# A change to a kernel

A Trainium2 kernel in raw Bass. Each change is traced through the code before it is run; then its result is given, and at the end why.

## The inputs

The reference program's inputs, by name, type and shape:

~~~text
x: float32 [12500, 96]
src: int32 [200000]
dst: int32 [200000]
edge_attr_32: float32 [200000, 32]
L1_gnn_W1_msg: float32 [96, 96]
L1_gnn_W1_edge: float32 [32, 96]
L1_gnn_W1_root: float32 [96, 96]
L1_gnn_b1: float32 [96]
L1_gnn_W2_msg: float32 [96, 96]
L1_gnn_W2_edge: float32 [32, 96]
L1_gnn_W2_root: float32 [96, 96]
L1_gnn_b2: float32 [96]
~~~

## The kernel

This version passes the check below.

~~~python
from contextlib import ExitStack
import numpy as np
import concourse.bass as bass
from concourse import mybir
F32 = mybir.dt.float32
BF16 = mybir.dt.bfloat16
I32 = mybir.dt.int32
U32 = mybir.dt.uint32
ALU = mybir.AluOpType
ACT = mybir.ActivationFunctionType
P = 128
N, D = 12500, 96
E, DE = 200000, 32
BATCHES = E // P
REST = E - P * BATCHES
COLS = BATCHES + 1
UNIT = 11
UNITS = BATCHES // UNIT
PAIRS = UNITS // 2
GROUPS = (4, 4, 3)
G = len(GROUPS)
TILES = -(-N // P)
LEFT = N - (TILES - 1) * P
CHUNK = 7
CHUNKS = TILES // CHUNK
NPAD = P * TILES
X = D + 2
WIDE = NPAD + P
BIG = float(np.finfo(np.float32).max)
EPS = 1e-5
SLOPE = 0.01
ROUNDS = 4
ARENA = 10112
BANK = 512
PREP_START = 3
PREP_ALL = 17
PREP_MAX = 23
assert UNIT * UNITS == BATCHES and UNITS % 2 == 0 and CHUNK * CHUNKS == TILES and CHUNKS % 2 == 0
assert sum(GROUPS) == UNIT and (G * 2) % 2 == 0 and REST == 64
def known(q):
    return isinstance(q, int)
def after(q, n):
    return q >= n if known(q) else True
def pipeline(engine, body, lag):
    first = 2 + lag + (2 + lag) % 2
    pairs = (CHUNKS - first - 1) // 2
    for k in range(first):
        body(k, k % 2)
    with engine.Fori(0, pairs) as i:
        for s in range(2):
            body(i * 2 + (first + s), s)
    for k in range(first + 2 * pairs, CHUNKS + lag):
        body(k, k % 2)
def has(k, lag):
    return 0 <= k - lag < CHUNKS if known(k) else True
def gnn(nc, x, srcs, cur, prev, nxt, eat, wm1, we1, wr1, b1, wm2, we2, wr2, b2, out):
    with ExitStack() as ctx:
        def sb(name, shape, dt=F32):
            return ctx.enter_context(nc.sbuf_tensor(name, shape, dt))
        def sem(name):
            return ctx.enter_context(nc.semaphore(name))
        def sems(name, of, slots=0):
            one = (lambda n: [sem(f"{n}_slot{s}") for s in range(slots)]) if slots else sem
            return {k: one(f"{name}_{k}") for k in of}
        tables = [nc.dram_tensor(f"table{r}", (NPAD, D), F32).ap() for r in range(ROUNDS)]
        comp = sb("comp", [X, WIDE])
        xs = sb("xs", [P, TILES * D])
        root = sb("root", [P, TILES * D])
        part = [root[:, k * COLS:(k + 1) * COLS] for k in range(6)]
        cur_i, prev_i, next_i = (part[k].bitcast(I32) for k in range(3))
        hi_i, relf = prev_i, part[1]
        node1, startf, endf = part[3:6]
        src_sb = sb("src_sb", [P, COLS], I32)
        meta = sb("meta", [P, UNITS, 4, UNIT], BF16)
        meta_t = sb("meta_t", [P, 4])
        start_b = sb("start_b", [P, COLS], BF16)
        base = sb("base", [1, COLS], I32)
        node_base = sb("node_base", [1, TILES], I32)
        base_f = sb("base_f", [1, TILES])
        idx_u = sb("idx_u", [P, 2, UNIT], U32)
        meta_u = sb("meta_u", [P, 2, 2, UNIT])
        bit_u = sb("bit_u", [P, 2, UNIT], BF16)
        rows_u = sb("rows_u", [P, 2, UNIT, X])
        idx_t = sb("idx_t", [P, 1], U32)
        bit_t = sb("bit_t", [P, 1], BF16)
        cont_t = sb("cont_t", [P, 1], BF16)
        rows_t = sb("rows_t", [P, X])
        arena = sb("arena", [P, ARENA])
        def carve(at, shape, dt=F32, parts=P):
            n = int(np.prod(shape[1:]))
            w = n if dt == F32 else n // 2
            v = arena[0:parts, at:at + w]
            v = v if dt == F32 else v.bitcast(dt)
            names = "abcd"[:len(shape) - 1]
            if len(names) > 1:
                v = v.rearrange(f"p ({' '.join(names)}) -> p {' '.join(names)}",
                                **{c: m for c, m in zip(names, shape[1:])})
            return v, at + w
        hot_u, at = carve(0, [P, 2, UNIT, P])
        hot_t, at = carve(at, [P, P])
        eat_u, at = carve(at, [DE, 2, UNIT * P], parts=DE)
        eat_t, at = carve(at, [DE, REST], parts=DE)
        run_g, at2 = carve(at, [D, 2, 4 * P], parts=D)
        flag_g, at2 = carve(at2, [D, 2, 4 * P], parts=D)
        runT_g, at2 = carve(at2, [P, 2, 4, D])
        tile_u, at3 = carve(at, [P, 2, UNIT, TILES], BF16)
        tile_t, at3 = carve(at3, [P, TILES], BF16)
        assert max(at2, at3) <= ARENA
        win_c, at = carve(0, [P, 2, CHUNK, X])
        spread_c, at = carve(at, [P, 2, CHUNK, P])
        hbuf, at = carve(at, [P, 2, CHUNK, D])
        nout, at = carve(at, [P, 2, CHUNK, D])
        hT, at = carve(at, [D + 1, 2, CHUNK * P], parts=D + 1)
        tmp, at = carve(at, [P, CHUNK, D])
        win_f, at = carve(at, [X, 2, CHUNK, P], parts=X)
        assert at <= ARENA
        scale = sb("scale", [P, TILES])
        rel_c = sb("rel_c", [P, 2, CHUNK])
        node_rel = sb("node_rel", [P, TILES])
        tile_at = sb("tile_at", [P, TILES])
        stats = sb("stats", [P, 2, CHUNK, 6])
        mv = sb("mv", [P, 2, CHUNK, 2])
        std = sb("std", [P, 2, CHUNK])
        rstd = sb("rstd", [P, 2, CHUNK])
        nbias = sb("nbias", [P, 2, CHUNK])
        eps = sb("eps", [P, 1])
        ident = sb("ident", [P, P])
        ident_b = sb("ident_b", [P, P], BF16)
        upto_b = sb("upto_b", [P, P], BF16)
        ones_b = sb("ones_b", [P, 1], BF16)
        iota_0 = sb("iota_0", [P, P])
        iota_1 = sb("iota_1", [P, P])
        iota_b = sb("iota_b", [P, TILES], BF16)
        wcat = sb("wcat", [D + 1, 2, 2 * D])
        we = sb("we", [DE, 2, D])
        ps = ctx.enter_context(nc.psum_tensor("ps", [P, 8 * BANK], F32))
        WIN, ROWS, FLAG, RUNT, COUNT = 0, 2 * BANK, 4 * BANK, 6 * BANK, 2 * BANK
        TRANS, PROD = 2 * BANK, 4 * BANK
        SPREAD = {0: 4 * BANK, 1: 0, 2: 0, 3: 4 * BANK}
        LAG_A2 = {0: 1, 1: 0, 2: 0, 3: 1}
        LAG_C = {1: 2, 2: 2}
        LAGS = {0: 1, 1: 3, 2: 3, 3: 1}
        POOL_HOTS = {0: 4, 1: 7, 2: 5, 3: 4}
        rounds, sums, maxima, projected = range(ROUNDS), (0, 1), (2, 3), (1, 2)
        s_dst, s_next, s_src, s_w, s_tail = sem("dst_in"), sem("next_dst_in"), sem("src_in"), sem("weights_in"), sem("tail_in")
        s_x = sems("x_in", range(CHUNKS // 2))
        const, xpad = sem("constants_made"), sem("x_padding_made")
        pool_go, dve_go = sem("pool_goes_on"), sem("dve_goes_on")
        prep, dveinit, cleared = sem("prep_steps"), sem("dve_init"), sem("comp_cleared")
        ranked = sem("ranks_in_psum")
        idx_ready, meta_ready = sems("idx_ready", rounds), sems("meta_ready", rounds)
        landed = {r: [[sem(f"rows_landed_{r}_slot{s}_group{b}") for b in range(G)] for s in range(2)] for r in rounds}
        tail_idx = sem("tail_idx_ready")
        tail_rows = sems("tail_rows_landed", rounds)
        eat_in = sems("edge_features_in", maxima, 2)
        hot_ready, picked, folded = sems("onehots_ready", rounds), sems("window_ready", rounds), sems("window_in_comp", rounds)
        tile_ready, counted = sem("tile_onehots_ready"), sem("segments_counted")
        count_steps = sem("count_steps")
        rows_ps, flags_ps, flags_sb = sems("rows_in_psum", maxima), sems("flags_in_psum", maxima), sems("flags_in_sbuf", maxima)
        scanned, runT_ps, runT_sb = sems("scanned", maxima), sems("running_transposed", maxima), sems("running_in_sbuf", maxima)
        wins = sems("windows_copied", rounds)
        win_ps, win_sb = sems("windows_transposed", rounds), sems("windows_in_sbuf", rounds)
        spread_1h, spread_ps = sems("spread_onehots_of_pool", rounds), sems("nodes_in_psum", rounds)
        spread_1h_dve = sems("spread_onehots_of_dve", [r for r in rounds if POOL_HOTS[r] < CHUNK])
        rel_ready, stepA = sems("node_rel_ready", rounds), sems("node_steps", rounds)
        stats_done, aggr_done, std_done = (sems(n, (0, 1)) for n in ("stats_done", "aggr_done", "std_done"))
        rstd_done, nbias_done, normed = (sems(n, (0, 1)) for n in ("rstd_done", "nbias_done", "normed"))
        ht_ps, ht_sb = sems("transposed", projected), sems("transposes_copied", projected)
        prod, root_sb = sems("products_ready", projected), sems("root_ready", projected)
        out_sb = sems("table_rows_ready", projected)
        tstored = sems("table_stored", rounds, 2)
        out_stored = sem("output_stored")
        STEPS = {0: 4, 1: 2, 2: 2, 3: 3}
        READ = {0: 3, 1: 1, 2: 1, 3: 1}
        def table_view(t, q):
            return t[bass.ds(q * (CHUNK * P), CHUNK * P), :].rearrange("(t p) d -> p t d", p=P)
        def chunk(buffer, q):
            return buffer[:, bass.ds(q * (CHUNK * D), CHUNK * D)].rearrange("p (t d) -> p t d", t=CHUNK)
        def groups(unit_slot):
            first = 0
            for b, n in enumerate(GROUPS):
                yield b, n, first, (G * unit_slot + b) % 2
                first += n
        def unit_pairs(engine, body):
            body(0, True, False)
            with engine.Fori(1, PAIRS - 1) as i:
                body(i, False, False)
            body(PAIRS - 1, False, True)
        def numbers(engine, ap):
            return nc.values_load_multi_w_load_instructions(
                ap, engines=[engine], min_val=0, max_val=NPAD,
                skip_runtime_bounds_check_because="ranks are below the count of nodes")[1]
        block = ctx.enter_context(nc.Block())
        @block.sync
        def _(sp):
            sp.wait_ge(xpad, 1)
            def load_x(g):
                t0, t1 = 2 * CHUNK * g, min(2 * CHUNK * (g + 1), TILES - 1)
                sp.dma_start(xs[:, t0 * D:t1 * D].rearrange("p (t d) -> p t d", d=D),
                             x[t0 * P:t1 * P, :].rearrange("(t p) d -> p t d", p=P)).then_inc(s_x[g], 16)
                if t1 == TILES - 1:
                    sp.dma_start(xs[0:LEFT, t1 * D:], x[t1 * P:N, :]).then_inc(s_x[g], 16)
            for g in range(3):
                load_x(g)
            for q in range(CHUNKS):
                sp.wait_ge(normed[0], q + 1)
                sp.dma_start(table_view(tables[0], q), hbuf[:, q % 2]).then_inc(tstored[0][q % 2], 16)
                if q % 2 == 0 and 3 + q // 2 < CHUNKS // 2:
                    load_x(3 + q // 2)
                elif q == 8:
                    sp.dma_start(src_sb[:, :], srcs).then_inc(s_src, 16)
                elif q == 9:
                    sp.dma_start(cur_i, cur).then_inc(s_dst, 16)
                elif q == 10:
                    sp.dma_start(prev_i, prev).then_inc(s_dst, 16)
            sp.dma_start(next_i, nxt).then_inc(s_next, 16)
            for r in (0, 1, 2):
                with sp.Fori(0, CHUNKS // 2) as i:
                    for s in range(2):
                        if r == 0:
                            sp.wait_ge(stepA[0], (i * 2 + s) * STEPS[0] + READ[0])
                        else:
                            sp.wait_ge(out_sb[r], i * 2 + (s + 1))
                        sp.dma_start(table_view(tables[r + 1], i * 2 + s), nout[:, s]).then_inc(tstored[r + 1][s], 16)
            with sp.Fori(0, CHUNKS - 1) as q:
                sp.wait_ge(stepA[3], q * STEPS[3] + STEPS[3])
                sp.dma_start(table_view(out, q), chunk(xs, q)).then_inc(out_stored, 16)
            sp.wait_ge(stepA[3], CHUNKS * STEPS[3])
            t0 = TILES - CHUNK
            sp.dma_start(out[t0 * P:(TILES - 1) * P, :].rearrange("(t p) d -> p t d", p=P),
                         xs[:, t0 * D:(TILES - 1) * D].rearrange("p (t d) -> p t d", d=D)).then_inc(out_stored, 16)
            sp.dma_start(out[(TILES - 1) * P:N, :], xs[0:LEFT, (TILES - 1) * D:]).then_inc(out_stored, 16)
            sp.wait_ge(out_stored, 16 * (CHUNKS + 1))
        @block.gpsimd
        def _(pool):
            pool.memset(ident[:], 0.0).then_inc(const, 1)
            pool.memset(ident_b[:], 0.0).then_inc(const, 1)
            pool.memset(upto_b[:], 1.0).then_inc(const, 1)
            pool.memset(ones_b[:], 1.0).then_inc(const, 1)
            pool.wait_ge(const, 4)
            for eye in (ident, ident_b):
                pool.affine_select(out=eye[:], in_=eye[:], compare_op=ALU.not_equal, fill=1.0, base=0,
                                   pattern=[[-1, P]], channel_multiplier=1).then_inc(const, 1)
            pool.affine_select(out=upto_b[:], in_=upto_b[:], compare_op=ALU.is_ge, fill=0.0, base=0,
                               pattern=[[1, P]], channel_multiplier=-1).then_inc(const, 1)
            pool.wait_ge(const, 7)
            pool.affine_select(out=upto_b[:], in_=upto_b[:], compare_op=ALU.is_gt, fill=0.0, base=0,
                               pattern=[[0, P]], channel_multiplier=1).then_inc(const, 1)
            for to, w, step, first in ((iota_0, P, 1, 0), (iota_1, P, 1, 1), (iota_b, TILES, 1, 0), (tile_at, TILES, P, 0)):
                pool.iota(to[:], pattern=[[step, w]], base=first, channel_multiplier=0,
                          allow_small_or_imprecise_dtypes=True).then_inc(const, 1)
            pool.memset(comp[:], 0.0).then_inc(cleared, 1)
            def gather(r, to, idx):
                return pool.indirect_dma_start(to, None, tables[r][:, :], bass.IndirectOffsetOnAxis(idx, 0))
            for r in range(ROUNDS):
                for s in range(2):
                    pool.wait_ge(tstored[r][s], 16 * (CHUNKS // 2))
                used = picked[r] if r in sums else rows_ps[r]
                def pair(i, first, last):
                    for s in range(2):
                        pool.wait_ge(idx_ready[r], i * 2 + (s + 1))
                        if not first:
                            pool.wait_ge(used, (i - 1) * (2 * G) + G * (s + 1))
                        pool.sem_inc(pool_go, 1)
                        for b, n, first_batch, _ in groups(s):
                            for c in range(first_batch, first_batch + n):
                                gather(r, rows_u[:, s, c, 0:D], idx_u[:, s, c:c + 1]).then_inc(landed[r][s][b], 16)
                unit_pairs(pool, pair)
                if r == 0:
                    pool.wait_ge(tail_idx, 1)
                gather(r, rows_t[0:REST, 0:D], idx_t[0:REST, :]).then_inc(tail_rows[r], 16)
                pool.wait_ge(folded[r], COLS)
                def spread(k, s):
                    if not has(k, 0):
                        return
                    pool.wait_ge(rel_ready[r], k + 1)
                    if after(k, 2):
                        pool.wait_ge(spread_ps[r], k - 1)
                    pool.sem_inc(pool_go, 1)
                    for j in range(POOL_HOTS[r]):
                        pool.tensor_scalar(spread_c[:, s, j, :], iota_1[:, :], rel_c[:, s, j:j + 1],
                                           None, ALU.is_equal).then_inc(spread_1h[r], 1)
                pipeline(pool, spread, 0)
        @block.scalar
        def _(act):
            act.wait_ge(dveinit, 1)
            for k, (wm, wr, b, wed) in enumerate(((wm1, wr1, b1, we1), (wm2, wr2, b2, we2))):
                act.dma_start(wcat[0:D, k, 0:D], wm).then_inc(s_w, 16)
                act.dma_start(wcat[0:D, k, D:2 * D], wr).then_inc(s_w, 16)
                act.dma_start(wcat[D:D + 1, k, D:2 * D], b.rearrange("(a d) -> a d", a=1)).then_inc(s_w, 16)
                act.dma_start(we[:, k, :], wed).then_inc(s_w, 16)
            def deviation(k, q, s):
                act.wait_ge(aggr_done[k], q * CHUNK + CHUNK)
                if after(q, 2):
                    act.wait_ge(rstd_done[k], q - 1)
                act.activation(std[:, s], mv[:, s, :, 1], ACT.Sqrt, bias=eps[:, 0:1]).then_inc(std_done[k], 1)
            def norm(k, q, s):
                act.wait_ge(nbias_done[k], q + 1)
                if after(q, 2):
                    if k == 0:
                        act.wait_ge(tstored[0][s], (q // 2) * 16)
                    else:
                        act.wait_ge(ht_ps[1], q - 1)
                for j in range(CHUNK):
                    m = act.activation(hbuf[:, s, j, :], xs[:, bass.ds(q * (CHUNK * D) + j * D, D)], ACT.Relu,
                                       bias=nbias[:, s, j:j + 1], scale=rstd[:, s, j:j + 1])
                m.then_inc(normed[k], 1)
            for q in range(CHUNKS + 1):
                if q < CHUNKS:
                    deviation(0, q, q % 2)
                if q:
                    norm(0, q - 1, (q - 1) % 2)
            act.wait_ge(s_src, 16)
            act.copy(idx_t[0:REST, :], src_sb[0:REST, BATCHES:COLS]).then_inc(tail_idx, 1)
            for r in range(ROUNDS):
                def stage_idx(u, s):
                    act.copy(idx_u[:, s, :], src_sb[:, bass.ds(u * UNIT, UNIT)]).then_inc(idx_ready[r], 1)
                def stage_meta(u, s, again):
                    at = bass.ds(u, 1)
                    if again:
                        act.wait_ge(hot_ready[r], (u - 1) * UNIT)
                        act.wait_ge(picked[r] if r in sums else rows_ps[r], (u - 1) * G)
                        if r == 0:
                            act.wait_ge(counted, u - 1)
                    if r == 0:
                        act.copy(meta_u[:, s], meta[:, at, 0:2, :]).then_inc(meta_ready[r], 1)
                        act.copy(bit_u[:, s], start_b[:, bass.ds(u * UNIT, UNIT)]).then_inc(meta_ready[r], 1)
                        act.copy(rows_u[:, s, :, D + 1], node1[:, bass.ds(u * UNIT, UNIT)]).then_inc(meta_ready[r], 1)
                    elif r == 1:
                        act.copy(meta_u[:, s, 0, :], meta[:, at, 0, :]).then_inc(meta_ready[r], 1)
                    else:
                        act.copy(meta_u[:, s, 0, :], meta[:, at, 2, :]).then_inc(meta_ready[r], 1)
                        act.copy(bit_u[:, s], meta[:, at, 3, :]).then_inc(meta_ready[r], 1)
                        act.dma_start(eat_u[:, s], eat[:, bass.ds(u * (UNIT * P), UNIT * P)]).then_inc(eat_in[r][s], 16)
                stage_idx(0, 0)
                stage_idx(1, 1)
                if r in (0, 2):
                    act.wait_ge(prep, PREP_MAX if r else PREP_ALL)
                for s in range(2):
                    act.wait_ge(tstored[r][s], 16 * (CHUNKS // 2))
                stage_meta(0, 0, False)
                if r in maxima:
                    act.dma_start(eat_t[:, :], eat[:, BATCHES * P:E]).then_inc(s_tail, 16)
                def copy_flags(g, gs, n, w=P):
                    act.wait_ge(flags_ps[r], g + 1)
                    if after(g, 2):
                        act.wait_ge(scanned[r], g - 1)
                    act.activation(flag_g[:, gs, 0:n * w], ps[0:D, FLAG + gs * BANK:FLAG + gs * BANK + n * w],
                                   ACT.Copy, scale=BIG).then_inc(flags_sb[r], 1)
                def copy_running(g, gs, n, edges=P):
                    act.wait_ge(runT_ps[r], g + 1)
                    if after(g, 2):
                        act.wait_ge(picked[r], g - 1)
                    act.copy(runT_g[0:edges, gs, 0:n, :].rearrange("p k d -> p (k d)"),
                             ps[0:edges, RUNT + gs * BANK:RUNT + gs * BANK + n * D]).then_inc(runT_sb[r], 1)
                def windows(g, gs, n, batch):
                    act.wait_ge(picked[r], g + 1)
                    for j, at in enumerate(numbers(act.engine, base[0:1, bass.ds(batch, n)])):
                        if not (known(batch) and batch == 0 and j == 0):
                            act.wait_ge(folded[r], batch + j)
                        act.copy(comp[0:D, bass.ds(at, P)], ps[0:D, WIN + gs * BANK + j * P:WIN + gs * BANK + (j + 1) * P]
                                 ).then_inc(folded[r], 1)
                def pair(i, first, last):
                    for s in range(2):
                        u = i * 2 + s
                        if r in sums and not (last and s == 1):
                            stage_meta(u + 1, 1 - s, not (first and s == 0))
                        for b, n, c, gs in groups(s) if r in maxima else ():
                            g = i * (2 * G) + (G * s + b)
                            done = first and s == 0
                            if not (done and b == 0):
                                copy_running(g - 1, 1 - gs, GROUPS[b - 1])
                            if last and s == 1 and b == G - 1:
                                copy_flags(g + 1, 1 - gs, 1, REST)
                            else:
                                copy_flags(g + 1, 1 - gs, GROUPS[(b + 1) % G])
                            if not (done and b < 2):
                                windows(g - 2, gs, GROUPS[b - 2], u * UNIT + (c - GROUPS[b - 1] - GROUPS[b - 2]))
                            if b == 0 and not (last and s == 1):
                                stage_meta(u + 1, 1 - s, not (first and s == 0))
                        if not last:
                            for b, n, _, _ in groups(s):
                                act.wait_ge(landed[r][s][b], i * (16 * n) + 16 * n)
                            stage_idx(u + 2, s)
                if r in maxima:
                    copy_flags(0, 0, GROUPS[0])
                unit_pairs(act, pair)
                if r in maxima:
                    g = G * UNITS
                    copy_running(g - 1, 1, GROUPS[-1])
                    windows(g - 2, 0, GROUPS[-2], BATCHES - GROUPS[-1] - GROUPS[-2])
                    copy_running(g, 0, 1, REST)
                    windows(g - 1, 1, GROUPS[-1], BATCHES - GROUPS[-1])
                    windows(g, 0, 1, BATCHES)
                act.wait_ge(folded[r], COLS)
                if r == 0:
                    act.wait_ge(count_steps, 3)
                def windows_of(k, s):
                    w = X if r == 0 else D
                    starts = numbers(act.engine, node_base[0:1, bass.ds(k * CHUNK, CHUNK)])
                    if after(k, 2):
                        act.wait_ge(win_ps[r], k - 1)
                    for j, at in enumerate(starts):
                        act.copy(win_f[0:w, s, j, :], comp[0:w, bass.ds(at, P)]).then_inc(wins[r], 1)
                def stage_rel(k, s):
                    if after(k, 2):
                        act.wait_ge(spread_1h[r], (k - 1) * POOL_HOTS[r])
                        if r in spread_1h_dve:
                            act.wait_ge(spread_1h_dve[r], (k - 1) * (CHUNK - POOL_HOTS[r]))
                    act.copy(rel_c[:, s], node_rel[:, bass.ds(k * CHUNK, CHUNK)]).then_inc(rel_ready[r], 1)
                def nodes(k, s):
                    if known(k) and k == 0:
                        if r:
                            stage_rel(0, 0)
                        windows_of(0, 0)
                    if has(k, 0):
                        act.wait_ge(win_ps[r], k + 1)
                        if after(k, 2):
                            act.wait_ge(spread_ps[r], k - 1)
                        w = X if r == 0 else D
                        act.copy(win_c[:, s, :, 0:w], ps[:, 0:CHUNK * P].rearrange("p (t c) -> p t c", c=P)[:, :, 0:w]
                                 ).then_inc(win_sb[r], 1)
                    if r in projected and has(k, LAG_C[r] + 1):
                        q, qs = k - LAG_C[r] - 1, (s + LAG_C[r] + 1) % 2
                        act.wait_ge(prod[r], q + 1)
                        if after(q, 2):
                            act.wait_ge(tstored[r + 1][qs], (q - qs) * 8)
                        pv = ps[:, PROD:PROD + CHUNK * 256].rearrange("p (t c) -> p t c", c=256)
                        act.copy(nout[:, qs], pv[:, :, 0:D]).then_inc(out_sb[r], 1)
                        act.copy(chunk(root, q), pv[:, :, D:2 * D]).then_inc(root_sb[r], 1)
                    if r == 1 and has(k, 1):
                        deviation(1, k - 1, 1 - s)
                    if not known(k) or k + 1 < CHUNKS:
                        if r:
                            stage_rel(k + 1, 1 - s)
                        windows_of(k + 1, 1 - s)
                    if r == 1 and has(k, 1):
                        norm(1, k - 1, 1 - s)
                pipeline(act, nodes, LAGS[r])
        @block.tensor
        def _(pe):
            pe.wait_ge(const, 12)
            pe.wait_ge(prep, PREP_START)
            for a in range(0, COLS, BANK):
                b = min(a + BANK, COLS)
                pe.matmul(ps[:, a:b], upto_b[:, :], start_b[:, a:b], start=True, stop=True)
            for a in range(0, COLS, BANK):
                b = min(a + BANK, COLS)
                m = pe.matmul(ps[0:1, 4 * BANK + a:4 * BANK + b], ones_b[:, :], start_b[:, a:b], start=True, stop=True)
            m.then_inc(ranked, 1)
            for r in range(ROUNDS):
                if r in sums:
                    w = X if r == 0 else D
                    def pair(i, first, last):
                        for s in range(2):
                            u = i * 2 + s
                            pe.wait_ge(hot_ready[r], u * UNIT + UNIT)
                            if r == 0:
                                pe.wait_ge(meta_ready[0], u * 3 + 3)
                            for b, n, c, gs in groups(s):
                                g = i * (2 * G) + (G * s + b)
                                pe.wait_ge(landed[r][s][b], i * (16 * n) + 16 * n)
                                if not (first and s == 0 and b < 2):
                                    pe.wait_ge(folded[r], u * UNIT + c - (GROUPS[b - 1] if b else GROUPS[-1]))
                                for j in range(n):
                                    m = pe.matmul(ps[0:w, WIN + gs * BANK + j * P:WIN + gs * BANK + (j + 1) * P],
                                                  rows_u[:, s, c + j, 0:w], hot_u[:, s, c + j, :], start=True, stop=True)
                                m.then_inc(picked[r], 1)
                            if r == 0:
                                pe.wait_ge(tile_ready, u * UNIT + UNIT)
                                for c in range(UNIT):
                                    m = pe.matmul(ps[0:1, COUNT:COUNT + TILES], bit_u[:, s, c:c + 1], tile_u[:, s, c, :],
                                                  start=(first and s == 0 and c == 0), stop=False, skip_group_check=True)
                                m.then_inc(counted, 1)
                    pe.wait_ge(prep, PREP_ALL)
                    unit_pairs(pe, pair)
                    pe.wait_ge(hot_ready[r], COLS)
                    pe.wait_ge(tail_rows[r], 16)
                    pe.wait_ge(folded[r], BATCHES - GROUPS[-1])
                    pe.matmul(ps[0:w, WIN:WIN + P], rows_t[0:REST, 0:w], hot_t[0:REST, :],
                              start=True, stop=True).then_inc(picked[r], 1)
                    if r == 0:
                        pe.wait_ge(tile_ready, COLS)
                        pe.matmul(ps[0:1, COUNT:COUNT + TILES], bit_t[0:REST, :], tile_t[0:REST, :],
                                  start=False, stop=True, skip_group_check=True).then_inc(counted, 1)
                else:
                    k = r - 2
                    if r == 2:
                        pe.wait_ge(s_w, 16 * 8)
                    def flags_of(g, gs, bits, w=P):
                        if after(g, 2):
                            pe.wait_ge(flags_sb[r], g - 1)
                        at = FLAG + gs * BANK
                        for j, bit in enumerate(bits):
                            m = pe.matmul(ps[0:D, at + j * w:at + (j + 1) * w], bit.to_broadcast([w, D]),
                                          ident_b[0:w, 0:w], start=True, stop=True)
                        m.then_inc(flags_ps[r], 1)
                    def unit_flags(g, gs, s, b):
                        c = sum(GROUPS[0:b])
                        flags_of(g, gs, [bit_u[:, s, c + j:c + j + 1] for j in range(GROUPS[b])])
                    def rows_of(g, gs, n, feats, rows, w=P):
                        if after(g, 2):
                            pe.wait_ge(scanned[r], g - 1)
                        at = ROWS + gs * BANK
                        pe.matmul(ps[0:D, at:at + n * w], we[:, k, :], feats, start=True, stop=False)
                        for j in range(n):
                            m = pe.matmul(ps[0:D, at + j * w:at + (j + 1) * w], rows[j], ident[0:w, 0:w],
                                          start=False, stop=(j == n - 1))
                        m.then_inc(rows_ps[r], 1)
                    def back(g, gs, n, w=P):
                        pe.wait_ge(scanned[r], g + 1)
                        if after(g, 2):
                            pe.wait_ge(runT_sb[r], g - 1)
                        for j in range(n):
                            m = pe.transpose(ps[0:w, RUNT + gs * BANK + j * D:RUNT + gs * BANK + (j + 1) * D],
                                             run_g[:, gs, j * w:(j + 1) * w], ident[0:D, 0:D])
                        m.then_inc(runT_ps[r], 1)
                    def pick(g, gs, n, hots, done, w=P):
                        pe.wait_ge(runT_sb[r], g + 1)
                        if after(g, 2):
                            pe.wait_ge(folded[r], done)
                        for j in range(n):
                            m = pe.matmul(ps[0:D, WIN + gs * BANK + j * P:WIN + gs * BANK + (j + 1) * P],
                                          runT_g[0:w, gs, j, :], hots[j], start=True, stop=True)
                        m.then_inc(picked[r], 1)
                    def pair(i, first, last):
                        for s in range(2):
                            u = i * 2 + s
                            for b, n, c, gs in groups(s):
                                g = i * (2 * G) + (G * s + b)
                                start = first and s == 0 and b == 0
                                bn = GROUPS[b - 1]
                                bs, bc = (s, c - bn) if b else (1 - s, UNIT - bn)
                                bdone = u * UNIT + c - bn - GROUPS[b - 2]
                                if not start:
                                    back(g - 1, 1 - gs, bn)
                                if b == 0:
                                    pe.wait_ge(eat_in[r][s], i * 16 + 16)
                                pe.wait_ge(landed[r][s][b], i * (16 * n) + 16 * n)
                                rows_of(g, gs, n, eat_u[:, s, c * P:(c + n) * P],
                                        [rows_u[:, s, c + j, 0:D] for j in range(n)])
                                if b < G - 1:
                                    unit_flags(g + 1, 1 - gs, s, b + 1)
                                elif not (last and s == 1):
                                    pe.wait_ge(meta_ready[r], u * 2 + 4)
                                    unit_flags(g + 1, 1 - gs, 1 - s, 0)
                                else:
                                    flags_of(g + 1, 1 - gs, [cont_t[0:REST, :]], REST)
                                if not start:
                                    if b <= 1:
                                        pe.wait_ge(hot_ready[r], u * UNIT + (UNIT if b else 0))
                                    pick(g - 1, 1 - gs, bn, [hot_u[:, bs, bc + j, :] for j in range(bn)], bdone)
                    pe.wait_ge(meta_ready[r], 2)
                    unit_flags(0, 0, 0, 0)
                    unit_pairs(pe, pair)
                    g, n = G * UNITS, GROUPS[-1]
                    back(g - 1, 1, n)
                    pe.wait_ge(tail_rows[r], 16)
                    pe.wait_ge(s_tail, 16 * (r - 1))
                    rows_of(g, 0, 1, eat_t[:, :], [rows_t[0:REST, 0:D]], REST)
                    pick(g - 1, 1, n, [hot_u[:, 1, UNIT - n + j, :] for j in range(n)], BATCHES - n - GROUPS[-2])
                    back(g, 0, 1, REST)
                    pe.wait_ge(hot_ready[r], COLS)
                    pick(g, 0, 1, [hot_t[0:REST, :]], BATCHES - n, REST)
                pe.wait_ge(folded[r], COLS)
                w = X if r == 0 else D
                at_spread, lag = SPREAD[r], LAG_A2[r]
                def nodes(k, s):
                    if has(k, 0):
                        pe.wait_ge(wins[r], k * CHUNK + CHUNK)
                        if after(k, 1):
                            pe.wait_ge(win_sb[r], k)
                            if at_spread == 0:
                                pe.wait_ge(stepA[r], (k - 1) * STEPS[r] + READ[r])
                        for j in range(CHUNK):
                            m = pe.transpose(ps[:, j * P:j * P + w], win_f[0:w, s, j, :], ident[0:w, 0:w])
                        m.then_inc(win_ps[r], 1)
                    if r in projected and has(k, LAG_C[r]):
                        q, qs = k - LAG_C[r], (s + LAG_C[r]) % 2
                        if r == 1:
                            pe.wait_ge(normed[1], q + 1)
                        else:
                            pe.wait_ge(stepA[2], q * STEPS[2] + STEPS[2])
                        if after(q, 1):
                            pe.wait_ge(ht_sb[r], q)
                        for j in range(CHUNK):
                            m = pe.transpose(ps[0:D, TRANS + j * P:TRANS + (j + 1) * P], hbuf[:, qs, j, :], ident[:, :])
                        m.then_inc(ht_ps[r], 1)
                    if has(k, lag):
                        q, qs = k - lag, (s + lag) % 2
                        pe.wait_ge(win_sb[r], q + 1)
                        pe.wait_ge(spread_1h[r], q * POOL_HOTS[r] + POOL_HOTS[r])
                        if r in spread_1h_dve:
                            pe.wait_ge(spread_1h_dve[r], q * (CHUNK - POOL_HOTS[r]) + (CHUNK - POOL_HOTS[r]))
                        if lag and after(q, 1):
                            pe.wait_ge(stepA[r], (q - 1) * STEPS[r] + READ[r])
                        for j in range(CHUNK):
                            m = pe.matmul(ps[:, at_spread + j * P:at_spread + j * P + w], spread_c[:, qs, j, :],
                                          win_c[:, qs, j, 0:w], start=True, stop=True)
                        m.then_inc(spread_ps[r], 1)
                    if r in projected and has(k, LAG_C[r]):
                        q, qs = k - LAG_C[r], (s + LAG_C[r]) % 2
                        pe.wait_ge(ht_sb[r], q + 1)
                        if after(q, 1):
                            pe.wait_ge(root_sb[r], q)
                        elif r == 1:
                            pe.wait_ge(s_w, 16 * 8)
                        for j in range(CHUNK):
                            m = pe.matmul(ps[:, PROD + 256 * j:PROD + 256 * j + 2 * D], hT[:, qs, j * P:(j + 1) * P],
                                          wcat[:, r - 1, :], start=True, stop=True)
                        m.then_inc(prod[r], 1)
                pipeline(pe, nodes, LAGS[r])
        @block.vector
        def _(dve):
            steps = [0]
            def step(ins):
                steps[0] += 1
                ins.then_inc(prep, 1)
                dve.wait_ge(prep, steps[0])
            def by_unit(v):
                return v[:, 0:BATCHES].rearrange("p (u k) -> p u k", k=UNIT)
            dve.memset(wcat[:], 0.0).then_inc(dveinit, 1)
            dve.memset(xs[LEFT // 32 * 32:P, (TILES - 1) * D:], 0.0).then_inc(xpad, 1)
            step(dve.memset(eps[:], EPS))
            def stats_of(k, q, s):
                if after(q, 2):
                    dve.wait_ge(nbias_done[k], q - 1)
                    dve.wait_ge(std_done[k], q - 1)
                dve.sem_inc(dve_go, 1)
                for j in range(CHUNK):
                    dve.bn_stats(stats[:, s, j, :], xs[:, bass.ds(q * (CHUNK * D) + j * D, D)]
                                 ).then_inc(stats_done[k], 1)
                dve.wait_ge(stats_done[k], q * CHUNK + CHUNK)
                dve.sem_inc(dve_go, 1)
                for j in range(CHUNK):
                    dve.bn_aggr(mv[:, s, j, :], stats[:, s, j, :]).then_inc(aggr_done[k], 1)
            def invert(k, q, s):
                dve.wait_ge(std_done[k], q + 1)
                if after(q, 2):
                    dve.wait_ge(normed[k], q - 1)
                dve.reciprocal(rstd[:, s], std[:, s]).then_inc(rstd_done[k], 1)
                dve.wait_ge(rstd_done[k], q + 1)
                dve.scalar_tensor_tensor(nbias[:, s], mv[:, s, :, 0], -1.0, rstd[:, s], ALU.mult,
                                         ALU.mult).then_inc(nbias_done[k], 1)
            for q in range(CHUNKS + 1):
                if q < CHUNKS:
                    if q % 2 == 0:
                        dve.wait_ge(s_x[q // 2], 32 if q == CHUNKS - 2 else 16)
                    stats_of(0, q, q % 2)
                if q:
                    invert(0, q - 1, (q - 1) % 2)
            dve.wait_ge(s_dst, 32)
            step(dve.tensor_tensor(startf, cur_i, prev_i, ALU.not_equal))
            step(dve.tensor_copy(start_b[:], startf))
            assert steps[0] == PREP_START
            step(dve.tensor_scalar(hi_i, cur_i, 7, None, ALU.arith_shift_right))
            step(dve.tensor_copy(meta[:, :, 1, :], by_unit(hi_i)))
            step(dve.tensor_copy(meta_t[:, 1:2], hi_i[:, BATCHES:]))
            dve.wait_ge(ranked, 1)
            step(dve.tensor_copy(relf, ps[:, 0:COLS]))
            step(dve.tensor_copy(meta[:, :, 0, :], by_unit(relf)))
            step(dve.tensor_copy(meta_t[:, 0:1], relf[:, BATCHES:]))
            incl = part[3][0:1]
            tot = ps[0:1, 4 * BANK:4 * BANK + COLS]
            dve.wait_ge(const, 12)
            step(dve.tensor_tensor_scan(incl, iota_1[0:1, 0:1].to_broadcast([1, COLS]), tot, 0.0, ALU.mult, ALU.add))
            step(dve.tensor_tensor(incl, incl, tot, ALU.subtract))
            step(dve.scalar_tensor_tensor(base[:], incl, -1.0, startf[0:1], ALU.add, ALU.add))
            step(dve.scalar_tensor_tensor(node1, cur_i, 1.0, startf, ALU.add, ALU.mult))
            step(dve.tensor_copy(rows_t[:, D + 1:X], node1[:, BATCHES:]))
            step(dve.memset(rows_t[:, D:D + 1], 1.0))
            step(dve.memset(rows_u[:, :, :, D], 1.0))
            step(dve.tensor_copy(bit_t[:], startf[:, BATCHES:]))
            assert steps[0] == PREP_ALL
            for r in range(ROUNDS):
                def hots(u, s, again, c0=0, c1=UNIT):
                    if c0 == 0:
                        per = {0: 3, 1: 1, 2: 2, 3: 2}[r]
                        dve.wait_ge(meta_ready[r], u * per + per)
                    if again and c0 == 0:
                        dve.wait_ge(picked[r], (u - 1) * G)
                        if r == 0:
                            dve.wait_ge(counted, u - 1)
                    for c in range(c0, c1):
                        dve.tensor_scalar(hot_u[:, s, c, :], iota_0[:, :], meta_u[:, s, 0, c:c + 1], None,
                                          ALU.is_equal).then_inc(hot_ready[r], 1)
                        if r == 0:
                            dve.tensor_scalar(tile_u[:, s, c, :], iota_b[:, :], meta_u[:, s, 1, c:c + 1], None,
                                              ALU.is_equal).then_inc(tile_ready, 1)
                def fold(batch, gs, n, w):
                    for j, at in enumerate(numbers(dve.engine, base[0:1, bass.ds(batch, n)])):
                        if not (known(batch) and batch + j == 0):
                            dve.wait_ge(folded[r], batch + j)
                        win = comp[0:w, bass.ds(at, P)]
                        dve.tensor_tensor(win, win, ps[0:w, WIN + gs * BANK + j * P:WIN + gs * BANK + (j + 1) * P],
                                          ALU.add).then_inc(folded[r], 1)
                for s in range(2):
                    dve.wait_ge(tstored[r][s], 16 * (CHUNKS // 2))
                hots(0, 0, False)
                if r == 0:
                    dve.wait_ge(s_next, 16)
                    step(dve.tensor_tensor(endf, cur_i, next_i, ALU.not_equal))
                    step(dve.tensor_tensor(relf, relf, endf, ALU.mult))
                    step(dve.scalar_tensor_tensor(relf, endf, -1.0, relf, ALU.add, ALU.add))
                    step(dve.tensor_copy(meta[:, :, 2, :], by_unit(relf)))
                    step(dve.tensor_copy(meta_t[:, 2:3], relf[:, BATCHES:]))
                    step(dve.tensor_scalar(meta[:, :, 3, :], by_unit(startf), -2.0, 1.0, ALU.mult, ALU.add))
                    dve.tensor_scalar(cont_t[:], startf[:, BATCHES:], -2.0, 1.0, ALU.mult, ALU.add).then_inc(dve_go, 1)
                    assert steps[0] == PREP_MAX
                    dve.wait_ge(cleared, 1)
                if r == 1:
                    dve.wait_ge(wins[0], TILES)
                    dve.memset(comp[0:D, :], 0.0).then_inc(cleared, 1)
                    dve.wait_ge(cleared, 2)
                def scan(g, gs, n, w=P):
                    dve.wait_ge(rows_ps[r], g + 1)
                    dve.wait_ge(flags_sb[r], g + 1)
                    if after(g, 2):
                        dve.wait_ge(runT_ps[r], g - 1)
                    if known(g) and g == 0:
                        initial = 0.0
                    else:
                        dve.wait_ge(scanned[r], g)
                        end = (GROUPS[-1] if w != P else prev_n) * P
                        initial = run_g[:, 1 - gs, end - 1:end]
                    dve.tensor_tensor_scan(run_g[:, gs, 0:n * w], flag_g[:, gs, 0:n * w],
                                           ps[0:D, ROWS + gs * BANK:ROWS + gs * BANK + n * w], initial,
                                           ALU.min, ALU.max).then_inc(scanned[r], 1)
                def pair(i, first, last):
                    nonlocal prev_n
                    for s in range(2):
                        u = i * 2 + s
                        for b, n, c, gs in groups(s):
                            g = i * (2 * G) + (G * s + b)
                            if r in sums:
                                dve.wait_ge(picked[r], g + 1)
                                fold(u * UNIT + c, gs, n, X if r == 0 else D)
                            else:
                                prev_n = GROUPS[b - 1]
                                scan(g, gs, n)
                            if b and not (last and s == 1):
                                cut = (UNIT + 1) // 2
                                hots(u + 1, 1 - s, not (first and s == 0), *((0, cut) if b == 1 else (cut, UNIT)))
                prev_n = 0
                unit_pairs(dve, pair)
                k = 0 if r in sums else 2
                if r == 0:
                    dve.tensor_scalar(tile_t[:, :], iota_b[:, :], meta_t[:, 1:2], None, ALU.is_equal).then_inc(tile_ready, 1)
                dve.tensor_scalar(hot_t[:, :], iota_0[:, :], meta_t[:, k:k + 1], None, ALU.is_equal).then_inc(hot_ready[r], 1)
                if r in sums:
                    dve.wait_ge(picked[r], G * UNITS + 1)
                    fold(BATCHES, 0, 1, X if r == 0 else D)
                else:
                    scan(G * UNITS, 0, 1, REST)
                if r == 0:
                    dve.wait_ge(counted, UNITS + 1)
                    dve.tensor_tensor_scan(base_f[:], iota_1[0:1, 0:1].to_broadcast([1, TILES]), ps[0:1, COUNT:COUNT + TILES], 0.0,
                                           ALU.mult, ALU.add).then_inc(count_steps, 1)
                    dve.wait_ge(count_steps, 1)
                    dve.tensor_tensor(base_f[:], base_f[:], ps[0:1, COUNT:COUNT + TILES], ALU.subtract).then_inc(count_steps, 1)
                    dve.wait_ge(count_steps, 2)
                    dve.tensor_copy(node_base[:], base_f[:]).then_inc(count_steps, 1)
                dve.wait_ge(folded[r], COLS)
                lag = LAG_A2[r]
                if r in projected:
                    dve.memset(hT[D:D + 1], 1.0).then_inc(dve_go, 1)
                def spread_of(k, s):
                    dve.wait_ge(rel_ready[r], k + 1)
                    if after(k, 2):
                        dve.wait_ge(spread_ps[r], k - 1)
                    for j in range(POOL_HOTS[r], CHUNK):
                        dve.tensor_scalar(spread_c[:, s, j, :], iota_1[:, :], rel_c[:, s, j:j + 1],
                                          None, ALU.is_equal).then_inc(spread_1h_dve[r], 1)
                def nodes(k, s):
                    if r == 0 and has(k, 0):
                        dve.wait_ge(win_sb[0], k + 1)
                        if after(k, 2):
                            dve.wait_ge(spread_1h[0], (k - 1) * POOL_HOTS[0])
                            dve.wait_ge(spread_1h_dve[0], (k - 1) * (CHUNK - POOL_HOTS[0]))
                        at = bass.ds(k * CHUNK, CHUNK)
                        dve.tensor_tensor(rel_c[:, s], win_c[:, s, :, D + 1], tile_at[:, at],
                                          ALU.subtract).then_inc(rel_ready[0], 1)
                        dve.tensor_tensor(node_rel[:, at], win_c[:, s, :, D + 1], tile_at[:, at],
                                          ALU.subtract).then_inc(dve_go, 1)
                    if r in spread_1h_dve:
                        if lag == 0:
                            if known(k) and k == 0:
                                spread_of(0, 0)
                            if not known(k) or k + 1 < CHUNKS:
                                spread_of(k + 1, 1 - s)
                        elif has(k, 0):
                            spread_of(k, s)
                    if r in projected and has(k, LAG_C[r]):
                        q, qs = k - LAG_C[r], (s + LAG_C[r]) % 2
                        dve.wait_ge(ht_ps[r], q + 1)
                        if after(q, 2):
                            dve.wait_ge(prod[r], q - 1)
                        dve.tensor_copy(hT[0:D, qs, :], ps[0:D, TRANS:TRANS + CHUNK * P]).then_inc(ht_sb[r], 1)
                    if r == 1 and has(k, 1):
                        invert(1, k - 1, 1 - s)
                    if not has(k, lag):
                        return
                    q, qs = k - lag, (s + lag) % 2
                    n = STEPS[r]
                    def a(ins, done):
                        ins.then_inc(stepA[r], 1)
                        if done < n:
                            dve.wait_ge(stepA[r], q * n + done)
                    dve.wait_ge(spread_ps[r], q + 1)
                    sv = ps[:, SPREAD[r]:SPREAD[r] + CHUNK * P].rearrange("p (t c) -> p t c", c=P)
                    agg, here = sv[:, :, 0:D], chunk(xs, q)
                    at = bass.ds(q * CHUNK, CHUNK)
                    by = scale[:, at].unsqueeze(2).to_broadcast([P, CHUNK, D])
                    if after(q, 1):
                        dve.wait_ge(stepA[r], q * n)
                    if r == 0:
                        a(dve.tensor_scalar(scale[:, at], sv[:, :, D], 1.0, None, ALU.max), 1)
                        dve.sem_inc(dve_go, 1)
                        a(dve.reciprocal(scale[:, at], scale[:, at]), 2)
                        if after(q, 2):
                            dve.wait_ge(tstored[1][qs], (q - qs) * 8)
                        a(dve.tensor_tensor(nout[:, qs], agg, by, ALU.mult), 3)
                        a(dve.scalar_tensor_tensor(here, nout[:, qs], 0.5, here, ALU.mult, ALU.add), 4)
                    elif r == 1:
                        a(dve.tensor_tensor(tmp[:], agg, by, ALU.mult), 1)
                        a(dve.scalar_tensor_tensor(here, tmp[:], 0.5, here, ALU.mult, ALU.add), 2)
                        dve.wait_ge(stepA[1], q * n + n)
                        stats_of(1, q, qs)
                    else:
                        if not after(q, 1):
                            dve.wait_ge(root_sb[r - 1], CHUNKS)
                        a(dve.tensor_tensor(tmp[:], agg, chunk(root, q), ALU.add), 1)
                        if r == 2 and after(q, 2):
                            dve.wait_ge(ht_ps[2], q - 1)
                        a(dve.scalar_tensor_tensor(hbuf[:, qs], tmp[:], SLOPE, tmp[:], ALU.mult, ALU.max), 2)
                        if r == 3:
                            a(dve.tensor_tensor(here, here, hbuf[:, qs], ALU.add), 3)
                pipeline(dve, nodes, LAGS[r])
_INS = ["x", "srcs", "cur", "prev", "nxt", "eat", "W1_msg", "W1_edge", "W1_root", "b1",
        "W2_msg", "W2_edge", "W2_root", "b2"]
def kernel(x, src, dst, edge_attr_32, L1_gnn_W1_msg, L1_gnn_W1_edge, L1_gnn_W1_root, L1_gnn_b1,
           L1_gnn_W2_msg, L1_gnn_W2_edge, L1_gnn_W2_root, L1_gnn_b2):
    import concourse.bacc as bacc
    from concourse.bass_utils import run_bass_kernel_spmd as run
    def by_batch(v):
        return np.ascontiguousarray(v.reshape(COLS, P).T)
    fill = COLS * P - E
    srcs = by_batch(np.pad(np.asarray(src), (0, fill)))
    dsts = np.pad(np.pad(np.asarray(dst), (1, 0), constant_values=-1), (0, fill + 1), constant_values=-2)
    prev, cur, nxt = (by_batch(dsts[k:k + COLS * P]) for k in range(3))
    eat = np.ascontiguousarray(np.asarray(edge_attr_32).T)
    values = [x, srcs, cur, prev, nxt, eat, L1_gnn_W1_msg, L1_gnn_W1_edge, L1_gnn_W1_root, L1_gnn_b1,
              L1_gnn_W2_msg, L1_gnn_W2_edge, L1_gnn_W2_root, L1_gnn_b2]
    nc = bacc.Bacc("TRN2", target_bir_lowering=False, num_devices=1)
    arrays, args = {}, []
    for name, value in zip(_INS, values):
        a = np.ascontiguousarray(value)
        arrays[f"in_{name}"] = a
        args.append(nc.dram_tensor(f"in_{name}", a.shape, mybir.dt.from_np(a.dtype), kind="ExternalInput").ap())
    args.append(nc.dram_tensor("out_0", (N, D), F32, kind="ExternalOutput").ap())
    gnn(nc, *args)
    r = run(nc, [arrays], core_ids=[0])
    return r.results[0]["out_0"]
~~~

## The check

Each version is built for the chip and then run in the instruction-level simulator with its race detector on. The run must end, and the outputs must be finite and agree with the reference within bounds. A version can fail by a data race, a semaphore race, a deadlock, NaN or inf, wrong values, a read of memory that it has not written, or a refusal by the build. The simulator fills memory that was never written with NaN and refuses most reads of bytes that still belong to an earlier tile.

## Change 1, to the kernel above

~~~diff
--- before.py
+++ after.py
@@ -140,7 +140,7 @@
         LAG_A2 = {0: 1, 1: 0, 2: 0, 3: 1}
         LAG_C = {1: 2, 2: 2}
         LAGS = {0: 1, 1: 3, 2: 3, 3: 1}
-        POOL_HOTS = {0: 4, 1: 7, 2: 5, 3: 4}
+        POOL_HOTS = {0: 2, 1: 5, 2: 3, 3: 3}
         rounds, sums, maxima, projected = range(ROUNDS), (0, 1), (2, 3), (1, 2)
         s_dst, s_next, s_src, s_w, s_tail = sem("dst_in"), sem("next_dst_in"), sem("src_in"), sem("weights_in"), sem("tail_in")
         s_x = sems("x_in", range(CHUNKS // 2))
@@ -427,7 +427,11 @@
                             act.wait_ge(tstored[r + 1][qs], (q - qs) * 8)
                         pv = ps[:, PROD:PROD + CHUNK * 256].rearrange("p (t c) -> p t c", c=256)
                         act.copy(nout[:, qs], pv[:, :, 0:D]).then_inc(out_sb[r], 1)
-                        act.copy(chunk(root, q), pv[:, :, D:2 * D]).then_inc(root_sb[r], 1)
+                        rv = pv[:, :, D:2 * D]
+                        if known(q) and q == CHUNKS - 1:
+                            act.wait_ge(prod[r], CHUNKS + 1)
+                            rv = ps[:, SPREAD[r]:SPREAD[r] + CHUNK * P].rearrange("p (t c) -> p t c", c=P)[:, :, 0:D]
+                        act.copy(chunk(root, q), rv).then_inc(root_sb[r], 1)
                     if r == 1 and has(k, 1):
                         deviation(1, k - 1, 1 - s)
                     if not known(k) or k + 1 < CHUNKS:
@@ -605,10 +609,18 @@
                             pe.wait_ge(root_sb[r], q)
                         elif r == 1:
                             pe.wait_ge(s_w, 16 * 8)
+                        last = known(q) and q == CHUNKS - 1
+                        cols = D if last else 2 * D
                         for j in range(CHUNK):
-                            m = pe.matmul(ps[:, PROD + 256 * j:PROD + 256 * j + 2 * D], hT[:, qs, j * P:(j + 1) * P],
-                                          wcat[:, r - 1, :], start=True, stop=True)
+                            m = pe.matmul(ps[:, PROD + 256 * j:PROD + 256 * j + cols], hT[:, qs, j * P:(j + 1) * P],
+                                          wcat[:, r - 1, 0:cols], start=True, stop=True)
                         m.then_inc(prod[r], 1)
+                        if last:
+                            pe.wait_ge(stepA[r], q * STEPS[r] + READ[r])
+                            for j in range(CHUNK):
+                                m = pe.matmul(ps[:, at_spread + j * P:at_spread + j * P + D], hT[:, qs, j * P:(j + 1) * P],
+                                              wcat[:, r - 1, D:2 * D], start=True, stop=True)
+                            m.then_inc(prod[r], 1)
                 pipeline(pe, nodes, LAGS[r])
         @block.vector
         def _(dve):
~~~

### Trace

**Step 1. Inventory of the diff.**
- Hunk 1: `POOL_HOTS` goes from 4, 7, 5, 4 to 2, 5, 3, 3. It feeds Pool's loop bound, DVE's `spread_of`, the counts on `spread_1h` and `spread_1h_dve`, and the key list of `spread_1h_dve`, which gains round 1. The buffers are `spread_c` and `rel_c`.
- Hunk 2 (ACT `nodes`): for q = 13 the root copy waits `prod[r]` at 15 and reads PSUM at `SPREAD[r]` instead of the upper half of `PROD`.
- Hunk 3 (PE `nodes`): for q = 13 the `PROD` products have 96 columns. After a wait on `stepA[r]`, seven more matmuls write root products at `at_spread`, with one more increment of `prod[r]`.

Constants: TILES = 98, CHUNKS = 14, COLS = 1563.

**Step 2. Counts of one-hots.** Pool gives 2, 5, 3, 3 per chunk and DVE `range(POOL_HOTS[r], CHUNK)` gives 5, 2, 4, 4, so all seven slots are written. PE waits `q * POOL_HOTS[r] + POOL_HOTS[r]` and `q * (CHUNK - POOL_HOTS[r]) + (CHUNK - POOL_HOTS[r])`. In round 1 that is 5 and 2 at q = 0, 35 and 14 at q = 6, 70 and 28 at q = 13. All these lines derive from the dictionary. The printed list comes to about 151 semaphores, under the 256 on the core, of which some are reserved.

**Step 3. Does DVE really make round 1's share for every chunk?** `LAG_A2[1]` is 0, so `spread_of(0, 0)` and `spread_of(1, 1)` run at k = 0, then `spread_of(k + 1, 1 - s)`. With lag 3, `first` = 6 and `pairs` = 3. The loop covers k = 6 to 11 and the tail 12 to 16. At k = 12 chunk 13 is made; k = 13 and later are stopped by `k + 1 < CHUNKS`. Fourteen chunks, 28 increments.

**Step 4. Can round 1 now deadlock?** Here ACT has `deviation` before `stage_rel` and `norm` after, which round 2 lacks. Middle trip k = 8:
- DVE `spread_of(9)` needs `rel_ready` 10, from ACT's `stage_rel(9)` in its own trip 8, and `spread_ps` 8, from PE trip 7.
- ACT trip 8 reaches `stage_rel(9)` after `win_ps` 9, `prod` 6 (q = 5, PE trip 7) and `deviation(1, 7)`, which needs DVE trip 7's `stats_of`.
- `stage_rel(9)` needs `spread_1h_dve` 16, that is chunks 0 to 7; chunk 7 was made in DVE trip 6.
- PE trip 8's transposes need `wins` from ACT trip 7 and `stepA` 15 from DVE trip 7. PE trip 7's products need `ht_sb` 6 from DVE trip 7, behind `spread_of(8)`, which needs only ACT trip 7's `stage_rel(8)`.
- DVE trip 8's `invert(1, 7)` needs `std_done` from ACT trip 8, issued before `stage_rel(9)`. ACT's `norm(1, 7)` needs `invert`, and stands after `stage_rel(9)`.

Each edge goes to an earlier trip or an earlier place in the same trip, so no cycle forms.

**Step 5. Overwrites of `rel_c` and `spread_c`.** `stage_rel(k)` waits for both engines' reads of chunk k-2, since `if r in spread_1h_dve` now covers round 1. `spread_of(k)` waits `spread_ps` at k-1, PE's read of chunk k-2 in that slot. At entry, `spread_c` (words 1372 to 3164) lies over `hot_u`, `hot_t` and part of `eat_u`; `dve.wait_ge(folded[r], COLS)` follows the last pick. Toward round 2, the new `hot_u` writes follow `tstored[2]`, which follows `out_sb`, `prod` and, in PE order, every spread. `rel_c` carries ACT's data, so DVE has no unwaited read of its own write.

**Step 6. PE's last trip, round 1.** q = 13 arises at k = 15, in the static tail, so `known(q)` holds. `hT[:, 1, ...]` and `wcat` both have 97 partitions. The first seven matmuls write columns 2048 + 256j to +96 in banks 4 to 7, and `prod` becomes 14. The wait is 13·2 + 1 = 27. The second set writes 128j to 128j + 96: j = 0..3 in bank 0, j = 4..6 in bank 1, none crossing a bank. `prod` becomes 15. The moving operand is `wcat[:, r - 1, D:2 * D]`, holding root weights and bias; the lower half keeps its zeroed bias row.

**Step 7. Is anyone still using banks 0 and 1?** The Trainium skill's PSUM page says two engines in one bank and quadrant collide whatever the addresses. The users were ACT's `win_c` copy of chunk 13, closed by PE's own `win_sb` 14 wait before that spread, and DVE's read of `agg`. In round 1 `agg` appears only in the first step; in round 2 likewise, in `agg + root`. Both have READ 1, so 27 covers the last read. Later DVE trips return at `has(k, lag)`. ACT's `nout` copy may overlap the second set, but reads banks 4 to 7.

Each matmul is a closed group with `start=True, stop=True`. Clearing bits over the bank leaves the neighbours' data, and nothing accumulates there.

**Step 8. ACT's consumer.** q = 13 is k = 16, static. ACT waits `prod` 14, copies `nout`, waits 15, then copies a 128 × 7 × 96 view into `chunk(root, 13)`, the same shape. Only PE increments `prod`, in order, so 15 can only mean the second set finished. DVE's waits on `prod` reach at most q - 1 = 12. The increment of `root_sb` still makes 14, which round 3 needs from round 2.

In round 2 the old root chunk 13 is read at `stepA[2]` 27; ACT's overwrite follows PE's wait on 28.

**Step 9. The longer life of `hT`, banks and weights into the next round.** The table can now be stored before the second set ends, since `out_sb` depends on 14. DVE's early `hots` touch words 0 to 2816 and `eat_u` 2944 to 5760; `hT` slot 1 is 6748 to 7644. `flag_g` from 6848 overlaps it, but `copy_flags` follows ACT's wait on 15 and PE's later `flags_ps`. `run_g` is written after `rows_ps`, also later on PE. Bank 0 is next written by `pick`, on PE after `meta_ready[r]` 2, which ACT raises after its root copy in its FIFO queue. Bank 1 goes the same way.

**Step 10. Remaining rounds.** In round 0, DVE's wait before rewriting `rel_c` uses (k-1)·2 and (k-1)·5, matching its counts. Round 3 has three and four. Round 2's final wait is 27, already covered by 28. New names `rv`, `cols` and `last` are assigned before use on every path.

**Step 11. Weighing.** No fault survived. The riskiest access is PE's root product into banks 0 and 1, closed on the writing side by `pe.wait_ge(stepA[r], q * STEPS[r] + READ[r])` and on the reading side by `act.wait_ge(prod[r], CHUNKS + 1)`. The added DVE work in round 1 is next, closed by the trip ordering of step 4. The forecast is a pass.

Verdict before the run: it passes the check (chance of passing: 90 in 100).

### Result

The version passed the check.

## Why change 1 passed

A near version failed with a data race:

~~~text
PsumBankConflict: PSUM bank conflict (core 0): Activation READ(ps) and the earlier PE WRITE(ps) both use PSUM bank 4, partitions 0-31, and nothing orders them: the earlier instruction is PE instruction #5287 and engine Activation is only synchronized with PE instructions through #5285.
Prior Instruction I-7109 :  PE Matmult out=[dt.float32@ps_set+2400:[[4096, 128], [1, 96]]] in=[dt.float32@wcat_set+96:[[384, 97], [1, 96]], dt.float32@arena_set+6876:[[10112, 97], [1, 128]]] start_tensor_calc=True stop_tensor_calc=True tile_size=(128, 128) tile_position=(0, 0) 
[cut]
~~~

From that version to this one (the hunks that bear on the fault; one other is left out):

~~~diff
--- before.py
+++ after.py
@@ -428,7 +428,9 @@
                         pv = ps[:, PROD:PROD + CHUNK * 256].rearrange("p (t c) -> p t c", c=256)
                         act.copy(nout[:, qs], pv[:, :, 0:D]).then_inc(out_sb[r], 1)
+                        rv = pv[:, :, D:2 * D]
                         if known(q) and q == CHUNKS - 1:
                             act.wait_ge(prod[r], CHUNKS + 1)
-                        act.copy(chunk(root, q), pv[:, :, D:2 * D]).then_inc(root_sb[r], 1)
+                            rv = ps[:, SPREAD[r]:SPREAD[r] + CHUNK * P].rearrange("p (t c) -> p t c", c=P)[:, :, 0:D]
+                        act.copy(chunk(root, q), rv).then_inc(root_sb[r], 1)
                     if r == 1 and has(k, 1):
                         deviation(1, k - 1, 1 - s)
@@ -608,8 +610,15 @@
                         elif r == 1:
                             pe.wait_ge(s_w, 16 * 8)
-                        for c, cols in ((0, D), (D, D)) if known(q) and q == CHUNKS - 1 else ((0, 2 * D),):
+                        last = known(q) and q == CHUNKS - 1
+                        cols = D if last else 2 * D
+                        for j in range(CHUNK):
+                            m = pe.matmul(ps[:, PROD + 256 * j:PROD + 256 * j + cols], hT[:, qs, j * P:(j + 1) * P],
+                                          wcat[:, r - 1, 0:cols], start=True, stop=True)
+                        m.then_inc(prod[r], 1)
+                        if last:
+                            pe.wait_ge(stepA[r], q * STEPS[r] + READ[r])
                             for j in range(CHUNK):
-                                m = pe.matmul(ps[:, PROD + 256 * j + c:PROD + 256 * j + c + cols],
-                                              hT[:, qs, j * P:(j + 1) * P], wcat[:, r - 1, c:c + cols], start=True, stop=True)
+                                m = pe.matmul(ps[:, at_spread + j * P:at_spread + j * P + D], hT[:, qs, j * P:(j + 1) * P],
+                                              wcat[:, r - 1, D:2 * D], start=True, stop=True)
                             m.then_inc(prod[r], 1)
                 pipeline(pe, nodes, LAGS[r])
~~~

The weak place is chunk 13. Once `prod[r]` is 14, ACT copies `nout` from banks 4 to 7 while PE issues its second matmul set. No semaphore keeps the two apart, so only different banks do. Here that set writes `ps[:, at_spread + j * P:at_spread + j * P + D]`; `SPREAD` is 0 in rounds 1 and 2, so it writes banks 0 and 1.

The near version put the set in the upper halves at `PROD + 256 * j + c`, and its wait for `CHUNKS + 1` came only after the `nout` copy. The message names that PE write at `ps_set+2400`, which is 2048 + 256 + 96, so j = 1 in bank 4, with `wcat_set+96`. The Activation read is likely the `nout` copy.

Banks 0 and 1 are free by then. `pe.wait_ge(stepA[r], q * STEPS[r] + READ[r])`, 27, follows DVE's read of the spread result, and PE had already waited for `win_sb`. ACT reads the new products after `prod` 15.

The deciding rule is in the Trainium skill's PSUM page and the message: two engines may not use one bank and quadrant at once, even at other columns. The simulator pass does not settle a chip run, which was not run.

The trace in hindsight. The forecast was right. Step 7 decided it: the `nout` copy "reads banks 4 to 7" while the second set writes 0 and 1.

Step 4, "which needs only ACT trip 7's `stage_rel(8)`", is false: `spread_of(8)` also waits `spread_ps` 7, from PE trip 6. That is an earlier trip, so the conclusion stands.

Step 5, "`rel_c` carries ACT's data", is false in round 0, where DVE writes it; `dve.wait_ge(rel_ready[r], k + 1)` covers that read.

The pass settles, for the simulator, the deadlock doubt of step 4 and the arena overlaps of steps 5 and 9. No step rested on left-out lines.

To carry over. When a PE product is split in two and the first half is signalled early, check that the second half writes no PSUM bank and quadrant the early reader still reads, and that the borrowed banks' last readers are waited for.
